# A change to a kernel

A Trainium2 kernel in raw Bass. Each change is traced through the code before it is run; then its result is given, and at the end why.

## The inputs

From the reference program:

~~~python
kernel_name = 'mk_decoder_postln_d1_seqx_r8_ef5c97'
~~~

The reference program's inputs, by name, type and shape:

~~~text
x: float32 [32, 128, 128]
ctx_1024: float32 [32, 77, 128]
L0_attn_in_proj_w: float32 [772, 128]
L0_attn_conv_w: float32 [512, 1, 4]
L0_attn_conv_b: float32 [512]
L0_attn_norm_w: float32 [256]
L0_attn_out_proj_w: float32 [128, 256]
L0_attn_dt_bias: float32 [4]
L0_attn_A_log: float32 [4]
L0_attn_D_param: float32 [4]
L0_xattn_Wq: float32 [128, 128]
L0_xattn_bq: float32 [128]
L0_xattn_Wk: float32 [128, 128]
L0_xattn_bk: float32 [128]
L0_xattn_Wv: float32 [128, 128]
L0_xattn_bv: float32 [128]
L0_ffn_keys: float32 [16, 128]
L0_ffn_w1: float32 [16, 512, 128]
L0_ffn_b1: float32 [16, 512]
L0_ffn_w2: float32 [16, 128, 512]
L0_ffn_b2: float32 [16, 128]
L0_ffn_rw: float32 [16, 128]
L0_ffn_rb: float32 [16]
~~~

## The kernel

This version passes the check below. Parts that the changes do not touch are left out, as marked.

~~~python
from contextlib import ExitStack
import numpy as np
import concourse.bass as bass
from concourse import mybir
F32 = mybir.dt.float32
F32R = mybir.dt.float32r
F16 = mybir.dt.float16
BF16 = mybir.dt.bfloat16
I32 = mybir.dt.int32
U32 = mybir.dt.uint32
ALU = mybir.AluOpType
ACT = mybir.ActivationFunctionType
AX_X = mybir.AxisListType.X
PE, ACTE, SPE = mybir.EngineType.PE, mybir.EngineType.Activation, mybir.EngineType.SP
P = 128
SEQS, L, D = 32, 128, 128
TOKENS = SEQS * L
LC = 77
HEADS, HD = 4, 64
INNER = HEADS * HD
CONV = INNER + 2 * P
TAPS = 4
PLAIN, TAPPED = (0, 1), (2, 3)
E, TOPK, FF = 16, 4, 512
NF = FF // P
EPS = 1e-5
GT = 4
GROUPS = SEQS // GT
GTOK = GT * L
PADT = 132
OFF = TAPS - 1
# ... lines 32 to 43 left out
ROWS_RING, WD_RING, Y_RING, HID_RING = 8, 28, 16, 3
# ... lines 45 to 48 left out
MULTIPLES = TOKENS // P
ROW_W = 130
W_COL, DST_COL = 128, 129
W_SCALE = 64.0
# ... lines 53 to 59 stand in the diff
WORDS = PLANNED // WORD
def decoder_layer(nc, x, xT, ctxT, in_wT, conv_w, conv_wc, conv_b, norm_w, out_wT, dt_bias, a_log, d_param,
                  wq, bq, wk, bk, wv, bv, keysT, w1T, b1T, w2T, b2, rwT, rb, out):
    with ExitStack() as ctx:
# ... lines 64 to 68 left out
        def sem(name):
            if name not in sems:
                sems[name] = ctx.enter_context(nc.semaphore(name))
            return sems[name]
        def wait(eng, name, count):
            if not (isinstance(count, int) and count <= 0):
                eng.wait_ge(sem(name), count)
        def wait_load(eng, name, g, p):
            if p is None:
                wait(eng, name, 16 * g + 16)
            else:
                wait(eng, name, 8 * (g - p) + 16)
# ... lines 81 to 83 left out
        ident = sb("ident", [P, P])
        ident16 = sb("ident16", [P, P], F16)
        causal = sb("causal", [P, P])
        after = sb("after", [P, P], F32R)
# ... lines 88 to 101 left out
        conv_hi = sb("conv_hi", [P, TAPS, CONV], F32R)
        conv_lo = sb("conv_lo", [P, TAPS, CONV], F32R)
        z_hi = sb("z_hi", [P, INNER], F32R)
        z_lo = sb("z_lo", [P, INNER], F32R)
        convb = sb("convb", [P, 4])
        convb_half = sb("convb_half", [P, 4])
        tap_w = sb("tap_w", [P, 4, TAPS])
        tap_half = sb("tap_half", [P, 4, TAPS])
        out_wn = sb("out_wn", [P, 2, D])
        normw = sb("normw", [P, 2])
        dcol = sb("dcol", [P, 2])
        d_diag = sb("d_diag", [P, 2, P])
        dtb = sb("dtb", [P, HEADS])
        alog = sb("alog", [P, HEADS])
        a_exp = sb("a_exp", [P, HEADS])
        wq_s = sb("wq_s", [P, D])
        wk_s = sb("wk_s", [P, D])
        wv_n = sb("wv_n", [P, D])
        bq_s = sb("bq_s", [P, 1])
        bk_s = sb("bk_s", [P, 1])
        bv_n = sb("bv_n", [P, D])
        keys_s = sb("keys_s", [P, E])
        rw_s = sb("rw_s", [P, E])
        rb_s = sb("rb_s", [P, E])
        keys_sq = sb("keys_sq", [P, E])
        route_w = sb("route_w", [P, E])
# ... lines 128 to 137 left out
        b2_16 = sb("b2_16", [P, E, D], F16)
# ... lines 139 to 141 left out
        def take(*shape):
            n = int(np.prod(shape))
            v = arena[:, used["at"]:used["at"] + n]
            used["at"] += n
            assert used["at"] <= ARENA, used["at"]
            if len(shape) == 2:
                v = v.rearrange("p (a b) -> p a b", b=shape[1])
            if len(shape) == 3:
# ... lines 150 to 157 stand in the diff
        after_f = take(P)
        before_f = take(P)
        out_w = take(2, D)
        wv_s = take(D)
        bv_s = take(D)
# ... lines 163 to 167 left out
        z_gate = take(GT, INNER)
        xdt = take(GT, INNER)
        cb_masked = take(GT, L)
        decay = [take(HEADS, L) for _ in range(2)]
        gatedT = take(GT, 2, P)
        res1 = take(GT, D)
        x1_at = used["at"]
        x1 = [take(GT, D) for _ in range(2)]
        junk = take(INNER)
# ... lines 177 to 212 left out
        dta = sb("dta", [P, 3, SEQS * HEADS])
        dta_g = [sb(f"dta_g{p}", [P, 3, GT * HEADS]) for p in range(2)]
        xT_g = [sb(f"xT_g{p}", [P, GT, L]) for p in range(2)]
        x_hi = [sb(f"x_hi{p}", [P, GT, PADT], F32R) for p in range(2)]
        x_lo = [sb(f"x_lo{p}", [P, GT, PADT], F32R) for p in range(2)]
# ... lines 218 to 228 left out
        b2_stage = rows[0][0:1, :, :, :].rearrange("p t k w -> p (t k w)")[:, 0:E * D]
        b2_lo = rows[1][0:1, :, :, :].rearrange("p t k w -> p (t k w)")[:, 0:E * D // 2].bitcast(F16)
# ... lines 231 to 269 left out
        pad_at = sb("pad_at", [1, E], I32)
        banks = [bank(f"bank{n}") for n in range(8)]
        front, segs, mids = banks[0:2], banks[2:4], banks[4:6]
# ... lines 273 to 279 stand in the diff
            ("v", 1), ("z0", 0), ("seg0", 0), ("seg1", 0), ("x1_T", 1), ("ranks", 2), ("early_counts", 3), ("z1", 0), ("q", 1),
            ("cb", 0), ("scores", 1), ("seg2", 0), ("turn_x", 0), ("seg3", 0), ("prob_T", 1), ("y0", 0))
        ACT_ORDER = (
            ("sumsq", 1), ("first_tap2", 0), ("first_tap3", 0), ("gate_T_out", 1), ("norm1", 2),
            ("w2_high", 2), ("split_x", -1), ("x2_T_out", 2), ("silu0", 0), ("row_high", 2), ("silu1", 0),
            ("tap_tanh2", 0), ("norm0", 1), ("tap_tanh3", 0), ("k_out", 1), ("x1_T_out", 1), ("top_exp", 2),
# ... lines 286 to 292 stand in the diff
            ("x_low", -1), ("mix2", 0), ("gate0", 0), ("mix3", 0), ("res2", 1))
        POOL_ORDER = (
            ("norm_b", 2), ("adt0", 0), ("norm_y", 1), ("send2", 3), ("norm_a", 1), ("send3", 3), ("adt1", 0),
            ("send0", 2), ("send1", 2))
        FIRST_LOOPED = 3
        def group_loop(eng, parts_of, order):
            def iteration(g, p):
                for part, lag in order:
                    if isinstance(g, int) and not 0 <= g - lag < GROUPS:
                        continue
                    parts_of[part](g - lag, (p - lag) % 2)
            for g in range(FIRST_LOOPED):
                iteration(g, g % 2)
            with eng.Fori(FIRST_LOOPED // 2, (GROUPS - 1) // 2) as i:
                iteration(2 * i + 1, 1)
                iteration(2 * i + 2, 0)
            iteration(GROUPS - 1, (GROUPS - 1) % 2)
            for g in range(GROUPS, GROUPS + 3):
                iteration(g, g % 2)
# ... lines 312 to 348 left out
        def w_half(layer, e, hl):
            if layer == 0:
                return (w1_hi, w1_lo)[hl][:, bass.ds(e, 1), :, :].rearrange("p e f m -> p (e f) m")
# ... lines 352 to 360 stand in the diff
            at = read_plan(pad_at, first, E // 2, engine, E * REGION - STEP)
            for e in range(E // 2):
                eng.dma_start(rows_dram[bass.ds(at[e], P), :], pad_rows[:, 0, :]).then_inc(sem("padded"), 16)
        @block.sync
# ... lines 365 to 388 stand in the diff
            load(wq_s[:, :], wq)
            load(wk_s[:, :], wk)
# ... lines 391 to 396 stand in the diff
                    wait(sp, "x_lo", g - 1)
                    load(xT_g[p][:, :, :], xT3[:, bass.ds(GT * g, GT), :], f"xT_loaded{p}")
                if isinstance(g, int) and g <= 1:
                    arena_free(sp)
                wait(sp, "res1", GT * (g - 1))
                sp.dma_start(x_tok[p], x[bass.ds(GT * g, GT), :, :].rearrange("s l d -> l s d")
                             ).then_inc(sem(f"x_loaded{p}"), 16)
            def load_ctx(g, p):
                wait(sp, "v_proj", g - 1)
                wait(sp, "k_proj", g - 1)
                sp.dma_start(ctx_s[p][:, :, 0:LC],
                             ctxT[:, bass.ds(GT * g, GT), :]).then_inc(sem(f"ctx_loaded{p}"), 16)
            def load_w(wT, first):
                def run(c, p):
                    for n in range(2):
                        wait(sp, "w_low", 4 * c + first + n - 1)
# ... lines 413 to 422 stand in the diff
            def load_block(j, cols, at):
                r, n = j % ROWS_RING, len(range(STEP)[cols])
                halves = rows_dram[bass.ds(at, n), 0:D].bitcast(F16).rearrange("r (a d) -> r a d", a=2)
                sp.dma_start(xgT[r][:, :, cols], halves, transpose=True).then_inc(sem(f"xg_loaded{r}"), 16)
                sp.dma_start(row_wd[j % WD_RING][:, cols.start // P:cols.stop // P, :],
                             rows_dram[bass.ds(at, n), W_COL:ROW_W].rearrange("(i p) w -> p i w", p=P)
                             ).then_inc(sem(f"xg_loaded{r}"), 16)
            def load_unit(first):
# ... lines 431 to 434 left out
                for j in range(first, first + len(rows_at)):
                    if j == ROWS_RING // 2:
                        sp.wait_ge(sem("w_low"), 2 * E)
                    if j >= ROWS_RING:
                        sp.wait_ge(sem("up"), 2 * (j - ROWS_RING) + 2)
                    if j >= WD_RING:
                        sp.wait_ge(parts_sem(j - WD_RING), parts_landed(j - WD_RING))
                    width = STEP // len(rows_at[j - first])
                    for h, at in enumerate(rows_at[j - first]):
                        load_block(j, slice(h * width, (h + 1) * width), at)
                    m = j + 3
                    if m < STEPS and two_experts(m):
                        for e, place in zip(ex[m - first], staged_at(m)):
                            sp.dma_start(place, w_all[:, bass.ds(e, 1), :].rearrange("p e w -> p (e w)")
# ... lines 449 to 453 left out
            sp.wait_ge(sem("padded"), 16 * E)
            for p in range(2):
                sp.wait_ge(sem(f"rows_sent{p}"), 16 * GT * TOPK * GROUPS // 2 + 16)
            sp.wait_ge(sem("plan"), N_PLAN)
# ... lines 458 to 460 left out
            sp.wait_ge(sem("counts"), 2)
            for p in range(2):
                sp.wait_ge(sem(f"x2_stored{p}"), 16 * (GROUPS // 2))
# ... lines 464 to 466 left out
            for j in range(STEPS - BATCH * BATCH_SEMS, STEPS, BATCH):
                sp.wait_ge(parts_sem(j), parts_landed(j))
            for f in range(GROUPS):
                if f >= PART_BUFS:
                    sp.wait_ge(sem("sum"), 2 * (f - PART_BUFS + 1))
                sp.dma_start(parts[f % PART_BUFS].rearrange("p t k d -> p (t k d)"), parts_v[f, :, :]
                             ).then_inc(sem(f"parts_loaded{f % PART_BUFS}"), 16)
            for p in range(2):
                sp.wait_ge(sem(f"stored{p}"), 16 * (GROUPS // 2))
        @block.gpsimd
        def _(pool):
            pool.memset(ident[:, :], 0.0).then_inc(sem("const0"), 1)
# ... lines 479 to 485 left out
            pool.memset(b2_16[:, :, :], 0.0).then_inc(c, 1)
# ... lines 487 to 491 left out
            for p in range(2):
                pool.memset(x_hi[p][:, :, :].bitcast(F32), 0.0).then_inc(c, 1)
                pool.memset(x_lo[p][:, :, :].bitcast(F32), 0.0).then_inc(c, 1)
# ... lines 495 to 531 left out
            def inv_sqrt(n, src, name_in, count, name_out, done_count):
                wait(pool, name_in, count)
                pool.tensor_tensor(var_e[n][:, :], src, eps4[:, :], ALU.add).then_inc(sem(name_out + "_e"), 1)
# ... lines 535 to 549 left out
            def send_rows(c_, p, t):
# ... lines 551 to 553 left out
                wait(pool, "dst", 2 * c_ + 1)
# ... lines 555 to 561 left out
            group_loop(pool, {"adt0": lambda g, p: spread_adt(g, p, 0),
# ... lines 563 to 565 left out
            def send_parts(j):
                pool.wait_ge(sem("y_scaled"), j + 1)
                gate()
                for h in range(HALVES):
                    dst = row_wd[j % WD_RING][:, h, 1:2].bitcast(U32)
                    pool.indirect_dma_start(parts_dram, bass.IndirectOffsetOnAxis(ap=dst, axis=0),
                                            y_s[j % Y_RING][:, h, :], None, bounds_check=limit, oob_is_err=False
                                            ).then_inc(parts_sem(j), 16)
            for j in range(STEPS):
                send_parts(j)
            for f in range(GROUPS):
# ... lines 577 to 597 stand in the diff
                def run(g, p):
                    if isinstance(g, int) and g == 0 and c == PLAIN[0]:
                        arena_free(act)
                    if c == PLAIN[0]:
                        wait(act, "y", GT * g)
                    wait(act, "conv", len(PLAIN) * g + PLAIN.index(c) + 1)
                    act.activation(xbc[:, c, :], front[c % 2][:, :], ACT.Identity, bias=convb_half[:, c:c + 1])
                    wait(act, "bc", len(TAPPED) * (g - 1) + TAPPED.index(c + 2) + 1)
                    act.activation(th[c % 2], front[c % 2][:, :], ACT.Tanh, bias=convb_half[:, c:c + 1]
                                   ).then_inc(sem("conv_tanh"), 1)
                return run
            def first_tap(c):
                def run(g, p):
                    if isinstance(g, int) and g == 0:
                        arena_free(act)
                    wait(act, "y", GT * g)
                    wait(act, "proj", len(TAPPED) * g + TAPPED.index(c) + 1)
                    act.activation(xbc[:, c, :], segs[c % 2][:, :], ACT.Identity, bias=convb_half[:, c:c + 1],
                                   scale=tap_half[:, c, TAPS - 1:TAPS]).then_inc(sem("first_tap"), 1)
                return run
            def tap_tanh(c):
                def run(g, p):
                    wait(act, f"taps{c}", (TAPS - 1) * (g + 1))
                    wait(act, "xbc", len(PLAIN) * g + PLAIN.index(c - 2) + 1)
                    act.activation(th[c % 2], xbc[:, c, :], ACT.Tanh).then_inc(sem("tap_tanh"), 1)
                return run
            def z_tanh(h):
                def run(g, p):
                    wait(act, "gatedT_ps", 2 * g)
                    wait(act, "sumsq", GT * g)
                    wait(act, "z_proj", 2 * g + h + 1)
# ... lines 629 to 632 left out
            def decays(t):
                def run(g, p):
                    wait(act, "seg", GT * g + t + 1)
                    wait(act, "y", GT * g + t - 1)
                    act.activation(decay[t % 2], segs[t % 2][:, :].rearrange("p (h l) -> p h l", h=HEADS),
                                   ACT.Exp).then_inc(sem("decay"), 1)
# ... lines 639 to 658 left out
            def x1_T(b, p):
                wait(act, "x1T_ps", b + 1)
                wait(act, "q_proj", b)
                act.activation(x1T_s[:, :], late[0][:, :], ACT.Copy).then_inc(sem("x1T"), 1)
# ... lines 663 to 666 left out
            def softmax(b, p):
# ... lines 668 to 670 left out
                for t in range(GT):
                    act.activation(prob[:, t, :], late[0][:, t * LC:(t + 1) * LC], ACT.Exp,
                                   bias=neg_max[:, t:t + 1], accum_out=prob_sum[:, t:t + 1]
                                   ).then_inc(sem("prob"), 1)
            def prob_T(b, p):
                wait(act, "probT_ps", b + 1)
                wait(act, "attended", b)
                act.activation(probT[0:LC, :, :], late[1][0:LC, :].rearrange("p (t l) -> p t l", t=GT),
                               ACT.Copy).then_inc(sem("probT"), 1)
            def x2_T(c, p):
                wait(act, "x2T_ps", c + 1)
# ... lines 682 to 687 stand in the diff
                               ).then_inc(sem("row_high"), 1)
                act.dma_start(x2_dram[bass.ds(c, 1), :, :].rearrange("o p n -> (o p) n"),
                              x2[p][:, :, :].rearrange("p t d -> p (t d)")).then_inc(sem(f"x2_stored{p}"), 16)
# ... lines 691 to 696 left out
            def norm0(g, p):
                wait(act, "x1T_ps", g - 1)
                wait(act, "res2", GT * (g - 1))
                normalise(0, g, res1, x1[p], "x1")
            def norm1(b, p):
                if not isinstance(b, int) or b >= 2:
# ... lines 703 to 706 left out
            def w_high(first):
                def run(c, p):
                    for n in range(2):
                        act.wait_ge(sem(f"w_loaded{n}"), 16 * (2 * c + first // 2 + 1))
                        act.activation(w_half(first, 2 * c + n, 0), w_stage[n][:, :].rearrange(
                            "p (f m) -> p f m", m=P), ACT.Copy, scale=W_SCALE).then_inc(sem("w_high"), 1)
                return run
            def top_exp(c, p):
                wait(act, "top_diff", c + 1)
                wait(act, "row_w", c)
                act.activation(e4[:, :, :], d4[:, :, :], ACT.Exp).then_inc(sem("top_exp"), 1)
# ... lines 718 to 728 left out
            def gelus(j, ex):
                p = j % 2
                wait(act, "hid_low", 2 * (j - 1))
                for f in range(NF):
# ... lines 733 to 741 left out
                    if f == 1:
                        wait(act, "down", j - HID_RING + 1)
                        act.wait_ge(sem("hidden"), NF * j + 2)
                        act.activation(hid16[j % HID_RING][:, 0:2, 0, :], hid[p][:, 0:2, :], ACT.Copy
# ... lines 746 to 753 left out
            def norm_out(f, p):
                act.wait_ge(sem("neg_mean"), f + 1)
                if not isinstance(f, int) or f >= 2:
# ... lines 757 to 766 left out
        @block.vector
        def _(dve):
            v = nc.vector
# ... lines 770 to 800 stand in the diff
            v.tensor_tensor(dt3[:, 0, :, :], dtv, dtb[:, :].unsqueeze(1).to_broadcast([P, SEQS, HEADS]), ALU.add
                            ).then_inc(sem("dt_done"), 1)
# ... lines 803 to 809 stand in the diff
            dve.wait_ge(sem("dt_done"), 4)
            v.scalar_tensor_tensor(dtw[:, 6, :], dtw[:, 5, :], 0.0, dtw[:, 2, :], ALU.is_equal, ALU.mult
                                   ).then_inc(sem("dt_done"), 1)
            v.tensor_scalar(dtw[:, 7, :], dtw[:, 5, :], 1e-30, None, ALU.max).then_inc(sem("dt_done"), 1)
            dve.wait_ge(sem("dt_done"), 6)
            v.reciprocal(dtw[:, 5, :], dtw[:, 7, :]).then_inc(sem("dt_done"), 1)
            dve.wait_ge(sem("dt_done"), 7)
            v.tensor_tensor(dtw[:, 7, :], dtw[:, 5, :], dtw[:, 2, :], ALU.mult).then_inc(sem("dt_done"), 1)
            dve.wait_ge(sem("dt_done"), 8)
            dve.wait_ge(sem("dt_act"), 3)
            v.tensor_tensor(dtw[:, 5, :], dtw[:, 7, :], dtw[:, 4, :], ALU.mult).then_inc(sem("dt_done"), 1)
            dve.wait_ge(sem("dt_done"), 9)
            v.tensor_tensor(dtw[:, 7, :], dtw[:, 5, :], dtw[:, 6, :], ALU.add).then_inc(sem("dt_done"), 1)
            dve.wait_ge(sem("dt_done"), 10)
# ... lines 824 to 830 stand in the diff
            dve.wait_ge(sem("dt_done"), 12)
            v.tensor_copy(dta[:, 1, :].bitcast(F32R), dtw[:, 1, :]).then_inc(sem("dt_done"), 1)
# ... lines 833 to 849 stand in the diff
                              ).then_inc(sem("dta_g"), 1)
            def silu(c):
                def run(g, p):
                    wait(dve, "conv_tanh", len(PLAIN) * g + PLAIN.index(c) + 1)
# ... lines 854 to 856 left out
            def taps(c):
                def run(g, p):
                    wait(dve, "first_tap", len(TAPPED) * g + TAPPED.index(c) + 1)
                    out_all = xbc[:, c, :].rearrange("p (t l) -> p t l", t=GT)
                    raw = segs[c % 2][:, :].rearrange("p (t l) -> p t l", t=GT)
                    for n, j in enumerate(range(TAPS - 2, -1, -1)):
                        late_by = TAPS - 1 - j
                        wait(dve, f"taps{c}", (TAPS - 1) * g + n)
                        v.scalar_tensor_tensor(out_all[:, :, late_by:L], raw[:, :, 0:L - late_by],
                                               tap_half[:, c, j:j + 1], out_all[:, :, late_by:L], ALU.mult, ALU.add
                                               ).then_inc(sem(f"taps{c}"), 1)
                return run
            def tapped_silu(c):
                def run(g, p):
                    wait(dve, "tap_tanh", len(TAPPED) * g + TAPPED.index(c) + 1)
# ... lines 872 to 881 left out
            def times_dt(g, p):
# ... lines 883 to 888 left out
                for h in range(2):
                    wait(dve, "x_turned", 2 * g + h + 1)
                    dtc = dta_g[p][:, 0, 2 * HEADS * h:2 * HEADS * (h + 1)]
                    v.tensor_tensor(xdt[:, 2 * h:2 * h + 2, :].rearrange("p t (h n) -> p (t h) n", n=HD),
                                    front[h][:, :].rearrange("p (a n) -> p a n", n=HD),
                                    dtc.unsqueeze(2).to_broadcast([P, 2 * HEADS, HD]), ALU.mult
                                    ).then_inc(sem("xdt"), 1)
            def mask_cb(g, p):
                wait(dve, "cb", g + 1)
                v.tensor_tensor(cb_masked, mids[0][:, :].rearrange("p (t l) -> p t l", t=GT),
                                causal[:, :].unsqueeze(1).to_broadcast([P, GT, L]), ALU.mult
                                ).then_inc(sem("cb_masked"), 1)
            def mix(t):
                def run(g, p):
                    wait(dve, "cb_masked", g + 1)
# ... lines 904 to 934 left out
            def residual1(g, p):
# ... lines 936 to 939 left out
                for t in range(GT):
                    v.scalar_tensor_tensor(res1[:, t, :], mids[1][:, t * D:(t + 1) * D], rstd[2][:, t:t + 1],
                                           x_tok[p][:, t, :], ALU.mult, ALU.add).then_inc(sem("res1"), 1)
# ... lines 943 to 974 left out
            def top_experts(c, p):
# ... lines 976 to 993 left out
                v.tensor_tensor(d4[:, :, :], top8[:, :, 0:TOPK], top8[:, :, 0:1].to_broadcast([P, GT, TOPK]),
                                ALU.subtract).then_inc(sem("top_diff"), 1)
            def chosen(c, p):
                wait(dve, "idx8", c + 1)
                v.tensor_copy(idx_f[:, :, :], idx8[:, :, 0:TOPK]).then_inc(sem("choice"), 1)
                wait(dve, "dst", 2 * c)
                v.tensor_scalar(rows[p][:, :, :, DST_COL].bitcast(U32),
                                dst_of[p][:, :].rearrange("p (t k) -> p t k", k=TOPK), 0.0, None, ALU.add
                                ).then_inc(sem("dst"), 1)
                v.tensor_scalar(dst_of[1 - p][:, :], dst_of[p][:, :], float(GTOK * TOPK), None, ALU.add
                                ).then_inc(sem("dst"), 1)
# ... lines 1005 to 1015 left out
            def weights(c, p):
# ... lines 1017 to 1058 left out
            def early_plan(c, p):
                if not isinstance(c, int) or c != EARLY_GROUPS - 1:
# ... lines 1061 to 1068 left out
                planned(v.tensor_tensor(scratch[:, :, 0:n], cnt[:, :].unsqueeze(2).to_broadcast([1, E, n]),
                                        full.unsqueeze(1).to_broadcast([1, E, n]), ALU.is_gt))
# ... lines 1071 to 1073 left out
                planned(v.tensor_tensor(taken_early[:, 0:E], early_upto[:, 1:E + 1], early_upto[:, 0:E], ALU.subtract))
                planned(v.tensor_scalar(per_early, taken_early[:, 0:E], -float(STEP), float(REGION),
                                        ALU.mult, ALU.add))
                planned(v.tensor_tensor(scratch, early_upto[:, 1:E + 1].unsqueeze(1).to_broadcast([1, EARLY, E]),
                                        step_no[:, 0:EARLY].unsqueeze(2).to_broadcast([1, EARLY, E]), ALU.is_le))
                planned(v.tensor_reduce(step_ef[:, 0:EARLY], scratch, AX_X, ALU.add))
                planned(v.tensor_tensor(scratch, scratch, per_early.unsqueeze(1).to_broadcast([1, EARLY, E]), ALU.mult))
                planned(v.tensor_reduce(row_f[:, 0:EARLY], scratch, AX_X, ALU.add))
                planned(v.scalar_tensor_tensor(row_f[:, 0:EARLY], step_no[:, 0:EARLY], float(STEP),
                                               row_f[:, 0:EARLY], ALU.mult, ALU.add))
# ... lines 1084 to 1090 stand in the diff
                       | {f"xbc{c}": silu(c) for c in PLAIN} | {f"taps{c}": taps(c) for c in TAPPED}
                       | {f"bc{c}": tapped_silu(c) for c in TAPPED} | {f"z_gate{h}": z_gates(h) for h in range(2)}
                       | {f"mix{t}": mix(t) for t in range(GT)} | {f"gate{h}": gates(h) for h in range(2)}, DVE_ORDER)
# ... lines 1094 to 1099 left out
            def plan_blocks():
                planned(v.scalar_tensor_tensor(left, taken_early[:, 0:E], -float(STEP), cnt[:, :], ALU.mult, ALU.add))
                planned(v.tensor_tensor(over, left.unsqueeze(2).to_broadcast([1, E, MULTIPLES]),
                                        multiples[:, :].unsqueeze(1).to_broadcast([1, E, MULTIPLES]), ALU.is_gt))
# ... lines 1104 to 1109 left out
            def plan_taken():
                summed_upto(pairs_upto[:, 1:E + 1], n_pairs, before_e)
                planned(v.tensor_scalar(pairs_upto, pairs_upto, float(LATER), None, ALU.min))
                planned(v.tensor_tensor(n_taken[:, 0:E], pairs_upto[:, 1:E + 1], pairs_upto[:, 0:E], ALU.subtract))
# ... lines 1114 to 1160 left out
            def scaled(j):
# ... lines 1162 to 1202 left out
            def neg_means(f, p):
                dve.wait_ge(sem("mv2"), f + 1)
                dve.wait_ge(sem("rstd2"), f + 1)
                if not isinstance(f, int) or f >= 2:
# ... lines 1207 to 1209 left out
            def summed(f, p):
                sum_parts(f, p)
                if not isinstance(f, int) or f >= 1:
# ... lines 1213 to 1218 left out
        def _(pe):
# ... lines 1220 to 1224 left out
            pe.wait_ge(sem("xT_loaded"), 64)
            pe.wait_ge(sem("in_w_loaded"), 16)
            for n in range(SEQS):
# ... lines 1228 to 1234 stand in the diff
                        wait(pe, "x_hi", g + 1)
                        wait(pe, "x_lo", g + 1)
                    wait(pe, "xdt", 2 * (g - 1) + c % 2 + 1)
                    ps = front[c % 2][:, :]
                    w = slice(c * P, (c + 1) * P)
                    for j in range(TAPS):
                        ins = three(ps, conv_hi[:, j, w], conv_lo[:, j, w], x_hi[p][:, :, j:j + L],
                                    x_lo[p][:, :, j:j + L], start=(j == 0), stop=(j == TAPS - 1))
                    ins.then_inc(sem("conv"), 1)
                return run
            def project(c):
                def run(g, p):
                    wait(pe, "x_hi", g + 1)
                    wait(pe, "x_lo", g + 1)
                    wait(pe, "decay", GT * g - 1 + c % 2)
                    w = slice(c * P, (c + 1) * P)
                    three(segs[c % 2][:, :], conv_hi[:, TAPS - 1, w], conv_lo[:, TAPS - 1, w],
                          x_hi[p][:, :, OFF:OFF + L], x_lo[p][:, :, OFF:OFF + L]).then_inc(sem("proj"), 1)
                return run
            def z_proj(h):
                def run(g, p):
                    wait(pe, "conv_tanh", len(PLAIN) * g + h + 1)
                    for t in (2 * h, 2 * h + 1):
                        ins = three(front[h][:, (t % 2) * INNER:(t % 2 + 1) * INNER],
                                    x_hi[p][:, t, OFF:OFF + L], x_lo[p][:, t, OFF:OFF + L],
                                    z_hi[:, :], z_lo[:, :])
                    ins.then_inc(sem("z_proj"), 1)
                return run
            def turn_x(g, p):
                if isinstance(g, int) and g == 0:
                    pe.wait_ge(sem("keys_sq"), 1)
                    mm(late[1][:, 0:E], ones[:, :], keys_sq[:, :], start=True, stop=True).then_inc(sem("keys_norm"), 1)
                    arena_free(pe)
                wait(pe, "xbc", len(PLAIN) * (g + 1))
# ... lines 1269 to 1276 left out
            def segments(t):
                def run(g, p):
                    wait(pe, "adt", 4 * g + 2 * (t // 2) + 2)
                    wait(pe, "decay", GT * g + t - 1)
                    if t < 2:
                        wait(pe, f"taps{TAPPED[t]}", (TAPS - 1) * (g + 1))
# ... lines 1283 to 1287 left out
            def pair_products(g, p):
                wait(pe, "bc", len(TAPPED) * (g + 1))
# ... lines 1290 to 1294 left out
            def outputs(t):
                def run(g, p):
                    wait(pe, "xdt", 2 * g + t // 2 + 1)
                    if t == 0:
                        wait(pe, "res1", GT * g)
                    if t == 2:
                        wait(pe, "cb_masked", g + 1)
# ... lines 1302 to 1395 left out
            def early_counts(c, p):
                if isinstance(c, int) and c == EARLY_GROUPS - 1:
                    pe.wait_ge(sem("carry"), EARLY_GROUPS)
                    pe.wait_ge(sem("xdt"), 2 * GROUPS)
# ... lines 1400 to 1414 left out
            pe.wait_ge(sem("b2_moved"), 16)
# ... lines 1416 to 1479 left out
def kernel(x, ctx_1024, L0_attn_in_proj_w, L0_attn_conv_w, L0_attn_conv_b, L0_attn_norm_w, L0_attn_out_proj_w,
# ... lines 1481 to 1489 left out
    (xx, cc, inw, cw, cb, nw, ow, dtb, al, dp, wq, bq, wk, bk, wv, bv, keys, w1, b1, w2, b2, rw, rb) = a
    laid = dict(
        x=xx, xT=xx.reshape(TOKENS, D).T, ctxT=cc.transpose(2, 0, 1), in_wT=inw.T,
        conv_w=cw.reshape(CONV, TAPS).T.reshape(-1), conv_wc=cw.reshape(4, P, TAPS).transpose(1, 0, 2), conv_b=cb.reshape(4, P).T, norm_w=nw.reshape(2, P).T,
        out_wT=ow.T.reshape(2, P, D).transpose(1, 0, 2), dt_bias=dtb, a_log=al, d_param=dp,
        wq=wq, bq=bq.reshape(P, 1), wk=wk, bk=bk.reshape(P, 1), wv=wv, bv=bv, keysT=keys.T,
        w1T=w1.transpose(2, 0, 1), b1T=b1.reshape(E, NF, P).transpose(2, 0, 1),
        w2T=w2.reshape(E, D, NF, P).transpose(3, 0, 2, 1).reshape(P, E, NF * D), b2=b2.reshape(1, E * D), rwT=rw.T, rb=rb)
# ... lines 1498 to 1507 left out
~~~

## The check

Each version is built for the chip and then run in the instruction-level simulator with its race detector on. The run must end, and the outputs must be finite and agree with the reference within bounds. A version can fail by a data race, a semaphore race, a deadlock, NaN or inf, wrong values, a read of memory that it has not written, or a refusal by the build. The simulator fills memory that was never written with NaN and refuses most reads of bytes that still belong to an earlier tile.

## Change 1, to the kernel above

~~~diff
--- before.py
+++ after.py
@@ -53,7 +53,8 @@
 SKIP_DST = 1 << 20
 NORM_FACT = float(1.0 / np.sqrt(np.float32(D)))
 N_CONST = 26
-N_WEIGHTS = 20
+N_WEIGHTS = 18
+PLAIN_W = len(PLAIN) * P
 N_SCALED = 9
 EARLY_PLANNED, PADS_PLANNED, N_PLAN = 18, 21, 57
 WORD = 4
@@ -150,8 +151,8 @@
                 v = v.rearrange("p (a b c) -> p a b c", b=shape[1], c=shape[2])
             return v
         in_w = take(CONV + INNER + HEADS)
-        conv_wb = take(TAPS, CONV)
-        conv_f = take(TAPS, CONV)
+        conv_wb = take(TAPS, PLAIN_W)
+        conv_f = take(TAPS, PLAIN_W)
         z_half = take(INNER)
         xT_all = take(SEQS, L)
         dtw = take(8, SEQS * HEADS)
@@ -273,7 +274,7 @@
         late = banks[6:8]
         block = ctx.enter_context(nc.Block())
         LOADS = (
-            ("load_x", -1), ("load_ctx", 0), ("load_w1", 1), ("load_w2", 1))
+            ("load_x", -1), ("load_ctx", 0), ("b2_move", 0), ("load_w1", 1), ("load_w2", 1))
         PE_ORDER = (
             ("y1", 1), ("attended", 2), ("y2", 1), ("y3", 1), ("proj2", 0), ("proj3", 0), ("gate_T0", 1),
             ("gate_T1", 1), ("conv0", 0), ("mixed", 1), ("x2_T", 2), ("conv1", 0), ("logits", 2), ("k", 1),
@@ -286,7 +287,7 @@
             ("z_tanh0", 0), ("z_tanh1", 0), ("q_out", 1), ("decay0", 0), ("decay1", 0), ("softmax", 1),
             ("prob_T_out", 1), ("decay2", 0), ("w1_high", 1), ("decay3", 0))
         DVE_ORDER = (
-            ("gate1", 1), ("dt", 0), ("w1_low", 2), ("shift1", 2), ("taps2", 0), ("taps3", 0), ("w2_low", 2),
+            ("gate1", 1), ("dt", 0), ("b2", 0), ("w1_low", 2), ("shift1", 2), ("taps2", 0), ("taps3", 0), ("w2_low", 2),
             ("res1", 1), ("xbc0", 0), ("top", 2), ("shift0", 1), ("v_out", 1), ("xbc1", 0), ("chosen", 2),
             ("bc2", 0), ("bc3", 0), ("slots", 2), ("weight", 2), ("positions", 2), ("z_gate0", 0),
             ("z_gate1", 0), ("neg_max", 1), ("early_plan", 3), ("cb_masked", 0), ("mix0", 0), ("xdt", 0), ("mix1", 0),
@@ -352,9 +353,8 @@
             return w2_16[:, bass.ds(e, 1), :, hl, :].rearrange("p e f m -> p (e f) m")
         def arena_free(eng):
             eng.wait_ge(sem("dt_proj"), 1)
-            eng.wait_ge(sem("masks_and_mixer"), 4)
+            eng.wait_ge(sem("masks_and_mixer"), 5)
             eng.wait_ge(sem("dt_done"), 14)
-            eng.wait_ge(sem("masks_and_mixer"), 2)
             eng.wait_ge(sem("scaled"), N_SCALED)
         def pad_experts(eng, engine, first):
             eng.wait_ge(sem("plan"), PADS_PLANNED)
@@ -365,24 +365,15 @@
         def _(sp):
             def load(dst, src, name="weights"):
                 sp.dma_start(dst, src).then_inc(sem(name), 16)
+            load(conv_wb, conv_w.rearrange("(j c) -> j c", j=TAPS)[:, 0:PLAIN_W].partition_broadcast(P), "conv_w_loaded")
             for q in range(4):
                 n = SEQS // 4
                 load(xT_all[:, n * q:n * q + n, :],
                      xT[:, n * L * q:n * L * (q + 1)].rearrange("d (s l) -> d s l", l=L), "xT_loaded")
-            load(conv_wb.rearrange("p j c -> p (j c)"), conv_w.partition_broadcast(P), "conv_w_loaded")
             xT3 = xT.rearrange("d (s l) -> d s l", l=L)
-            load(xT_g[0][:, :, :], xT3[:, 0:GT, :], "xT_loaded0")
-            load(dtb[:, :], dt_bias.partition_broadcast(P))
-            load(alog[:, :], a_log.partition_broadcast(P))
             load(convb[:, :], conv_b)
             load(tap_w[:, :, :], conv_wc)
-            load(out_w, out_wT)
             load(normw[:, :], norm_w)
-            for h in range(HEADS):
-                load(dcol[HD * (h % 2):HD * (h % 2) + HD, h // 2:h // 2 + 1],
-                     d_param[h:h + 1].partition_broadcast(HD))
-            load(wv_s, wv)
-            load(bv_s, bv.partition_broadcast(P))
             load(keys_s[:, :], keysT)
             load(rw_s[:, :], rwT)
             load(rb_s[:, :], rb.partition_broadcast(P))
@@ -391,6 +382,9 @@
             load(bq_s[:, :], bq)
             load(bk_s[:, :], bk)
             load(b1_s[:, :, :], b1T)
+            for h in range(HEADS):
+                load(dcol[HD * (h % 2):HD * (h % 2) + HD, h // 2:h // 2 + 1],
+                     d_param[h:h + 1].partition_broadcast(HD))
             load(b2_stage, b2, "b2_loaded")
             def load_x(g, p):
                 if not isinstance(g, int) or g > 0:
@@ -413,10 +407,12 @@
                         load(w_stage[n][:, :], wT[:, bass.ds(2 * c + n, 1), :].rearrange("d e f -> d (e f)"),
                              f"w_loaded{n}")
                 return run
+            def move_b2(g, p):
+                if isinstance(g, int) and g == 1:
+                    sp.wait_ge(sem("b2_split"), 2)
+                    load(b2_16[1:2, :, :].rearrange("p e d -> p (e d)"), b2_lo, "b2_moved")
             load_x(0, 0)
-            sp.wait_ge(sem("b2_split"), 2)
-            load(b2_16[1:2, :, :].rearrange("p e d -> p (e d)"), b2_lo, "b2_moved")
-            group_loop(sp, {"load_x": load_x, "load_w1": load_w(w1T, 0), "load_w2": load_w(w2T, 2), "load_ctx": load_ctx}, LOADS)
+            group_loop(sp, {"b2_move": move_b2, "load_x": load_x, "load_w1": load_w(w1T, 0), "load_w2": load_w(w2T, 2), "load_ctx": load_ctx}, LOADS)
             for p in range(2):
                 sp.wait_ge(sem(f"rows_sent{p}"), 16 * GT * TOPK * EARLY_GROUPS // 2 + 16)
             sp.wait_ge(sem("plan"), EARLY_PLANNED)
@@ -577,21 +573,32 @@
                 inv_sqrt(f % TOTALS, mv[f % TOTALS][:, :, 1], "mv2", f + 1, "rstd2", f + 1)
         @block.scalar
         def _(act):
-            act.dma_start(in_w, in_wT).then_inc(sem("in_w_loaded"), 16)
+            def load(dst, src, name="weights"):
+                act.dma_start(dst, src).then_inc(sem(name), 16)
+            load(in_w, in_wT, "in_w_loaded")
+            load(xT_g[0][:, :, :], xT.rearrange("d (s l) -> d s l", l=L)[:, 0:GT, :], "xT_loaded0")
+            load(dtb[:, :], dt_bias.partition_broadcast(P), "dt_w_loaded")
+            load(alog[:, :], a_log.partition_broadcast(P), "dt_w_loaded")
+            load(out_w, out_wT)
+            load(wv_s, wv)
+            load(bv_s, bv.partition_broadcast(P))
             def split_x(g, p):
                 wait_load(act, f"xT_loaded{p}", g, p)
                 wait(act, "z_proj", 2 * (g - 1))
                 wait(act, "x_lo", g - 1)
                 act.activation(x_hi[p][:, :, OFF:OFF + L], xT_g[p][:, :, :], ACT.Copy).then_inc(sem("x_hi"), 1)
+            act.wait_ge(sem("dt_w_loaded"), 32)
+            act.activation(a_exp[:, :], alog[:, :], ACT.Exp).then_inc(sem("dt_act"), 1)
             act.wait_ge(sem("constants"), N_CONST)
-            act.wait_ge(sem("mixer_w"), 2 + len(TAPPED))
-            act.activation(conv_hi[:, :, :], conv_f, ACT.Copy).then_inc(sem("mixer_high"), 1)
             split_x(0, 0)
             act.wait_ge(sem("mixer_w"), 1)
             act.activation(z_hi[:, :], z_half, ACT.Copy).then_inc(sem("mixer_high"), 1)
+            act.activation(conv_hi[:, TAPS - 1, PLAIN_W:CONV], in_w[:, INNER + PLAIN_W:INNER + CONV], ACT.Copy
+                           ).then_inc(sem("mixer_high"), 1)
+            act.wait_ge(sem("mixer_w"), 2)
+            act.activation(conv_hi[:, :, 0:PLAIN_W], conv_f, ACT.Copy).then_inc(sem("mixer_high"), 1)
             act.wait_ge(sem("dt_done"), 2)
             act.activation(dtw[:, 2, :], dtw[:, 1, :], ACT.Exp).then_inc(sem("dt_act"), 1)
-            act.activation(a_exp[:, :], alog[:, :], ACT.Exp).then_inc(sem("dt_act"), 1)
             act.wait_ge(sem("dt_done"), 3)
             act.activation(dtw[:, 4, :], dtw[:, 3, :], ACT.Ln).then_inc(sem("dt_act"), 1)
             def silu(c):
@@ -682,6 +689,8 @@
                 wait(act, "logits", c)
                 act.activation(x2T_s[:, :], late[0][:, :], ACT.Copy).then_inc(sem("x2T"), 1)
             def row_high(c, p):
+                if isinstance(c, int) and c == 0:
+                    act.wait_ge(sem("b2_moved"), 16)
                 wait(act, "x2", c + 1)
                 act.wait_ge(sem(f"rows_sent{p}"), 8 * GT * TOPK * (c - p) + 16)
                 act.activation(rows[p][:, :, 0, 0:D // 2].bitcast(F16), x2[p][:, :, :], ACT.Copy
@@ -770,31 +779,27 @@
             dve.wait_ge(sem("in_w_loaded"), 16)
             dve.wait_ge(sem("conv_w_loaded"), 16)
             v.tensor_scalar(z_half, in_w[:, 0:INNER], 0.5, None, ALU.mult).then_inc(sem("mixer_w"), 1)
-            v.scalar_tensor_tensor(conv_f, conv_wb, 0.5, in_w[:, INNER:INNER + CONV].unsqueeze(1).to_broadcast(
-                [P, TAPS, CONV]), ALU.mult, ALU.mult).then_inc(sem("mixer_w"), 1)
-            dve.wait_ge(sem("mixer_w"), 2)
-            for c in TAPPED:
-                v.tensor_copy(conv_f[:, TAPS - 1, c * P:(c + 1) * P], in_w[:, INNER + c * P:INNER + (c + 1) * P]
-                              ).then_inc(sem("mixer_w"), 1)
+            v.scalar_tensor_tensor(conv_f, conv_wb, 0.5, in_w[:, INNER:INNER + PLAIN_W].unsqueeze(1).to_broadcast(
+                [P, TAPS, PLAIN_W]), ALU.mult, ALU.mult).then_inc(sem("mixer_w"), 1)
             dve.wait_ge(sem("constants"), N_CONST)
             v.tensor_copy(after[:, :], after_f).then_inc(sem("masks_and_mixer"), 1)
             v.tensor_copy(before16[:, :], before_f).then_inc(sem("masks_and_mixer"), 1)
+            def x_low(g, p):
+                wait(dve, "x_hi", g + 1)
+                wait(dve, "z_proj", 2 * (g - 1))
+                v.tensor_tensor(x_lo[p][:, :, OFF:OFF + L], xT_g[p][:, :, :],
+                                x_hi[p][:, :, OFF:OFF + L].bitcast(F32), ALU.subtract).then_inc(sem("x_lo"), 1)
+            x_low(0, 0)
             dve.wait_ge(sem("mixer_high"), 1)
-            v.tensor_tensor(conv_lo[:, :, :], conv_f, conv_hi[:, :, :].bitcast(F32), ALU.subtract
+            v.tensor_tensor(z_lo[:, :], z_half, z_hi[:, :].bitcast(F32), ALU.subtract).then_inc(sem("masks_and_mixer"), 1)
+            dve.wait_ge(sem("mixer_high"), 2)
+            tapped = slice(PLAIN_W, CONV)
+            v.tensor_tensor(conv_lo[:, TAPS - 1, tapped], in_w[:, INNER + PLAIN_W:INNER + CONV],
+                            conv_hi[:, TAPS - 1, tapped].bitcast(F32), ALU.subtract).then_inc(sem("masks_and_mixer"), 1)
+            dve.wait_ge(sem("mixer_high"), 3)
+            v.tensor_tensor(conv_lo[:, :, 0:PLAIN_W], conv_f, conv_hi[:, :, 0:PLAIN_W].bitcast(F32), ALU.subtract
                             ).then_inc(sem("masks_and_mixer"), 1)
-            dve.wait_ge(sem("mixer_high"), 2)
-            v.tensor_tensor(z_lo[:, :], z_half, z_hi[:, :].bitcast(F32), ALU.subtract).then_inc(sem("masks_and_mixer"), 1)
-            dve.wait_ge(sem("weights"), 16 * N_WEIGHTS)
-            s = sem("scaled")
-            v.tensor_scalar(convb_half[:, :], convb[:, :], 0.5, None, ALU.mult).then_inc(s, 1)
-            v.tensor_scalar(tap_half[:, :, :], tap_w[:, :, :], 0.5, None, ALU.mult).then_inc(s, 1)
-            for c in range(2):
-                v.tensor_scalar(out_wn[:, c, :], out_w[:, c, :], normw[:, c:c + 1], None, ALU.mult).then_inc(s, 1)
-                v.tensor_scalar(d_diag[:, c, :], ident[:, :], dcol[:, c:c + 1], None, ALU.mult).then_inc(s, 1)
-            v.tensor_scalar(wv_n[:, :], wv_s, NORM_FACT, None, ALU.mult).then_inc(s, 1)
-            v.tensor_scalar(bv_n[:, :], bv_s, NORM_FACT, None, ALU.mult).then_inc(s, 1)
-            v.scalar_tensor_tensor(route_w[:, :], keys_s[:, :], 2.0, rw_s[:, :], ALU.mult, ALU.add).then_inc(s, 1)
-            v.tensor_tensor(keys_sq[:, :], keys_s[:, :], keys_s[:, :], ALU.mult).then_inc(sem("keys_sq"), 1)
+            dve.wait_ge(sem("dt_w_loaded"), 32)
             dve.wait_ge(sem("dt_proj"), 1)
             dtv = late[0][:, 0:SEQS * HEADS].rearrange("p (s h) -> p s h", h=HEADS)
             dt3 = dtw.rearrange("p n (s h) -> p n s h", h=HEADS)
@@ -803,7 +808,7 @@
             dve.wait_ge(sem("dt_done"), 1)
             v.scalar_tensor_tensor(dtw[:, 1, :], dtw[:, 0, :], -1.0, dtw[:, 0, :], ALU.mult, ALU.min
                                    ).then_inc(sem("dt_done"), 1)
-            dve.wait_ge(sem("dt_act"), 1)
+            dve.wait_ge(sem("dt_act"), 2)
             v.tensor_scalar(dtw[:, 3, :], dtw[:, 2, :], 1.0, None, ALU.add).then_inc(sem("dt_done"), 1)
             dve.wait_ge(sem("dt_done"), 3)
             v.tensor_scalar(dtw[:, 5, :], dtw[:, 3, :], -1.0, None, ALU.add).then_inc(sem("dt_done"), 1)
@@ -824,7 +829,6 @@
             v.scalar_tensor_tensor(dta[:, 0, :], dtw[:, 0, :], 0.0, dtw[:, 7, :], ALU.max, ALU.add
                                    ).then_inc(sem("dt_done"), 1)
             dve.wait_ge(sem("dt_done"), 11)
-            dve.wait_ge(sem("dt_act"), 2)
             v.scalar_tensor_tensor(dt3[:, 1, :, :], dta[:, 0, :].rearrange("p (s h) -> p s h", h=HEADS), -1.0,
                                    a_exp[:, :].unsqueeze(1).to_broadcast([P, SEQS, HEADS]), ALU.mult, ALU.mult
                                    ).then_inc(sem("dt_done"), 1)
@@ -833,17 +837,25 @@
             dve.wait_ge(sem("dt_done"), 13)
             v.tensor_tensor(dta[:, 2, :].bitcast(F32R), dtw[:, 1, :], dta[:, 1, :], ALU.subtract
                             ).then_inc(sem("dt_done"), 1)
-            dve.wait_ge(sem("b2_loaded"), 16)
-            b2_hi = b2_16[0:1, :, :].rearrange("p e d -> p (e d)")
-            v.tensor_scalar(b2_hi, b2_stage, W_SCALE, None, ALU.mult).then_inc(sem("b2_split"), 1)
-            dve.wait_ge(sem("b2_split"), 1)
-            v.scalar_tensor_tensor(b2_lo, b2_stage, W_SCALE, b2_hi, ALU.mult, ALU.subtract).then_inc(sem("b2_split"), 1)
-            def x_low(g, p):
-                wait(dve, "x_hi", g + 1)
-                wait(dve, "z_proj", 2 * (g - 1))
-                v.tensor_tensor(x_lo[p][:, :, OFF:OFF + L], xT_g[p][:, :, :],
-                                x_hi[p][:, :, OFF:OFF + L].bitcast(F32), ALU.subtract).then_inc(sem("x_lo"), 1)
-            x_low(0, 0)
+            dve.wait_ge(sem("weights"), 16 * N_WEIGHTS)
+            s = sem("scaled")
+            v.tensor_scalar(convb_half[:, :], convb[:, :], 0.5, None, ALU.mult).then_inc(s, 1)
+            v.tensor_scalar(tap_half[:, :, :], tap_w[:, :, :], 0.5, None, ALU.mult).then_inc(s, 1)
+            for c in range(2):
+                v.tensor_scalar(out_wn[:, c, :], out_w[:, c, :], normw[:, c:c + 1], None, ALU.mult).then_inc(s, 1)
+                v.tensor_scalar(d_diag[:, c, :], ident[:, :], dcol[:, c:c + 1], None, ALU.mult).then_inc(s, 1)
+            v.tensor_scalar(wv_n[:, :], wv_s, NORM_FACT, None, ALU.mult).then_inc(s, 1)
+            v.tensor_scalar(bv_n[:, :], bv_s, NORM_FACT, None, ALU.mult).then_inc(s, 1)
+            v.scalar_tensor_tensor(route_w[:, :], keys_s[:, :], 2.0, rw_s[:, :], ALU.mult, ALU.add).then_inc(s, 1)
+            v.tensor_tensor(keys_sq[:, :], keys_s[:, :], keys_s[:, :], ALU.mult).then_inc(sem("keys_sq"), 1)
+            def split_b2(g, p):
+                if not (isinstance(g, int) and g == 1):
+                    return
+                dve.wait_ge(sem("b2_loaded"), 16)
+                b2_hi = b2_16[0:1, :, :].rearrange("p e d -> p (e d)")
+                v.tensor_scalar(b2_hi, b2_stage, W_SCALE, None, ALU.mult).then_inc(sem("b2_split"), 1)
+                dve.wait_ge(sem("b2_split"), 1)
+                v.scalar_tensor_tensor(b2_lo, b2_stage, W_SCALE, b2_hi, ALU.mult, ALU.subtract).then_inc(sem("b2_split"), 1)
             def group_dt(g, p):
                 wait(dve, "adt", 4 * (g - 1))
                 v.tensor_copy(dta_g[p][:, :, :], dta[:, :, bass.ds(GT * HEADS * g, GT * HEADS)]
@@ -1084,7 +1096,7 @@
                 planned(v.tensor_scalar(step_row[:, 0:EARLY], row_f[:, 0:EARLY], float(E * REGION), None, ALU.min))
                 plan_words(0, EARLY // WORD, words[:, 0:EARLY // WORD, :])
                 assert n_plan[0] == EARLY_PLANNED
-            group_loop(dve, {"early_plan": early_plan, "dt": group_dt, "x_low": x_low, "xdt": times_dt, "cb_masked": mask_cb, "res1": residual1,
+            group_loop(dve, {"early_plan": early_plan, "dt": group_dt, "b2": split_b2, "x_low": x_low, "xdt": times_dt, "cb_masked": mask_cb, "res1": residual1,
                              "shift0": shift_of(0), "shift1": shift_of(1), "v_out": v_out, "neg_max": row_max, "res2": residual2,
                              "w1_low": w_low(0), "w2_low": w_low(2), "top": top_experts, "chosen": chosen,
                              "weight": weights, "slots": slots, "positions": positions}
@@ -1228,7 +1240,7 @@
                 ins = mm(late[0][:, HEADS * n:HEADS * (n + 1)], xT_all[:, n, :], in_w[:, INNER + CONV:],
                          start=True, stop=True)
             ins.then_inc(sem("dt_proj"), 1)
-            pe.wait_ge(sem("masks_and_mixer"), 4)
+            pe.wait_ge(sem("masks_and_mixer"), 5)
             def conv(c):
                 def run(g, p):
                     if c == PLAIN[0]:
~~~

### Trace

1. Hunks in order.
- Constants: `N_WEIGHTS` goes 20→18, `PLAIN_W` = 256 is new.
- Arena: `conv_wb` and `conv_f` shrink from 4×512 to 4×256 words, so later first-phase offsets drop by 2048 words.
- Orders: `b2_move` enters `LOADS`, `b2` enters `DVE_ORDER` after `dt`.
- `arena_free`: `masks_and_mixer` 4→5, the redundant wait for 2 goes.
- SP: `conv_wb` load moves first and is sliced; `xT_g[0]`, `dtb`, `alog`, `out_w`, `wv_s`, `bv_s` leave; `dcol` moves later; the b2 move becomes a loop part.
- ACT: gains those loads, `dt_w_loaded`, an early `a_exp`, and three `mixer_high` steps; `row_high` waits for `b2_moved`.
- DVE: `x_low(0, 0)` moves early, the mixer split is reordered, the scaled block moves after the dt chain, and the b2 split leaves the prologue for iteration 1.
- PE: waits for `masks_and_mixer` 5.

2. Weight counts. SP loads under `weights`: convb, tap_w, normw, keys, rw, rb, wq, wk, bq, bk, b1, four dcol = 15. ACT adds out_w, wv_s, bv_s. The total is 18, and `16 * N_WEIGHTS` needs every increment, so two issuing queues do no harm there. `dt_w_loaded` gets dtb and alog; both waits ask for 32, the full total.

3. Is `xT_loaded0` now ambiguous, fed by ACT's first load and SP's later ones? `load_x(2, 0)` waits for `x_lo` 1, which follows `x_hi` 1, which follows ACT's wait for 16. The later increments are ordered after that wait.

4. Convolution weights. Plain channels 0 and 1 are columns 0:256, and `conv` reads every tap there. Channels 2 and 3 are columns 256:512, and `project` reads only tap 3. ACT writes `conv_hi[:, TAPS - 1, PLAIN_W:CONV]` from `in_w` and `conv_hi[:, :, 0:PLAIN_W]` from `conv_f`; DVE writes matching `conv_lo` parts. Taps 0 to 2 of the tapped columns stay unwritten, but no printed matmul reads them. Tap 3 previously held the unscaled `in_w` copy, so values agree. ACT's read of `in_w` has no direct load wait, but `mixer_w` 1 comes from a DVE instruction behind `in_w_loaded` 16.

5. Mixer counters. `mixer_w`: z_half 1, conv_f 2; ACT waits for 1, then 2. `mixer_high`: z_hi 1, tapped 2, plain 3; DVE waits for 1, 2, 3 in that order. `masks_and_mixer`: after, before16, z_lo, two conv_lo parts = 5, matching PE and `arena_free`. `x_low(0, 0)` waits for `x_hi` 1, and ACT produces that before it waits for `mixer_w`. No cycle.

6. dt_act: a_exp 1, Exp 2, Ln 3. DVE waits for 2 before `dtw[:, 3, :]`, which covers both Exp and `a_exp`; the later wait for 3 covers Ln. The removed wait for 2 near `dt_done` 11 is covered earlier.

7. Arena reuse. First-phase readers finish behind `dt_proj`, five mixer steps, `dt_done` 14 and nine scaled steps. ACT's `in_w` read lies behind `mixer_high` 3, hence behind the fifth mixer step. `first_tap` and `silu0` call `arena_free` at group 0, as does `load_x`. The second-phase layout is partly left out; no printed writer lacks a chain.

8. b2 in the loop. In iteration 1 DVE runs `split_b2` near its start, and SP runs load_x(2), load_ctx(1), then the move. `load_x(2)` waits for `res1` 4, which DVE makes later in iteration 1, after the split. ACT's `row_high(0)` in iteration 2 waits for `b2_moved` 16. No cycle. Does a write to `rows[1]` beat the move's read? `chosen(1)` on DVE in iteration 3 goes through top and logits for group 1, which need ACT's `x2T` 2, issued after `row_high(0)`. `b2_stage` in `rows[0]` is read only by DVE, before that. Closed.

9. Now the waits lost with the removed b2 block. The dt chain ends with `v.tensor_tensor(dta[:, 2, :].bitcast(F32R), dtw[:, 1, :], dta[:, 1, :], ALU.subtract` incrementing `dt_done` to 14. Formerly DVE next did `b2_hi`, then `dve.wait_ge(sem("b2_split"), 1)`, a wait on a later instruction of its own in-order queue; that proved the `dta[:, 2]` write finished. That wait is now in `split_b2`.

10. What follows `dt_done` 14 now? `dve.wait_ge(sem("weights"), 16 * N_WEIGHTS)`, which only DMAs raise, then nine scaled instructions and `keys_sq`, none waiting on a DVE counter. Then iteration 0 opens: `gate1` has lag 1 and is skipped, `dt` runs `group_dt(0, 0)`. Its wait is `adt` at 4*(0-1) = -4, which `wait` drops. It reads `dta[:, :, 0:16]`, including row 2. `split_b2` comes after it and returns at g = 0.

11. Is any other proof available? The last DVE wait on its own counter is `dt_done` 13, which covers rows 0 and 1 but not row 2. The `x_low(0, 0)` wait moved ahead of the dt chain and was on ACT anyway. So writer and reader of `dta[:, 2, 0:16]` share an engine with no semaphore between them.

12. Does in-order issue save it? The Trainium skill's VectorE page says the DRAIN does not make a same-engine read-after-write safe and that a semaphore is treated as needed; it also measured that one intervening DVE op removes the stale read. Ten such ops stand here, so silicon values would probably be right. A race detector judges order by semaphores. The kernel's own style points that way: `mix` waits on `cb_masked`, `taps` on its own counter, and `chosen` on `dst` 2*c for a value written a whole group earlier on the same engine. Distance evidently does not excuse the wait.

13. Later groups: `group_dt(1, 1)` follows the DVE waits for `cb_masked` 1 in iteration 0, which cover `dta`. Only group 0 is exposed. `tap_half`, used by DVE `taps`, is covered through `first_tap`, since ACT passed `scaled` 9.

14. Remaining: the sliced `conv_w` broadcast gives [128, 4, 256], matching `conv_wb`; new engine operands are SBUF with equal shapes. Nothing points to a build refusal.

15. Weighing. Counts, layouts and loop movement hold. The one fault is the unordered read of `dta[:, 2]` by the first `group_dt`, present on every schedule because the order is fixed. Values would likely be right, so the failure expected is the detector's report of a data race. The doubt is whether the detector accepts ten intervening instructions on an in-order engine.

Verdict before the run: it fails with a data race (chance of passing: 32 in 100).

### Result

The version failed with a data race.

~~~text
RaceCondition: Single-core race (core 0)
READ(dta) without proper synchronization with prior op WRITE(dta) which is DVE instruction #22, but this READ is only synchronized with DVE instructions through #21.
Prior Instruction I-6918 : DVE TensorTensor wait:S[dt_done]>=13 out=[dt.float32r@dta_set+256:[[384, 128], [1, 128]]] in=[dt.float32@arena_set+7300:[[11430, 128], [1, 128]], dt.float32@dta_set+128:[[384, 128], [1, 128]]] op=AluOpType.subtract  update:S[dt_done]++1
Current Instruction I-6930 : DVE TensorCopy out=[dt.float32@dta_g0_set:[[48, 128], [1, 48]]] in=[dt.float32@dta_set:[[384, 128], [128, 3], [1, 16]]]  update:S[dta_g]++1
~~~

## Trying a fix

Steps 9 to 11 found this fault. DVE #22 in the message is the `subtract` into `dta[:, 2, :]`, issued behind `dt_done` 13; its own update makes 14. The READ into `dta_g0` is `group_dt(0, 0)`, proven only through #21. A repair needs a DVE wait for 14 before the loop.

~~~diff
--- before.py
+++ after.py
@@ -849,4 +849,5 @@
             v.scalar_tensor_tensor(route_w[:, :], keys_s[:, :], 2.0, rw_s[:, :], ALU.mult, ALU.add).then_inc(s, 1)
             v.tensor_tensor(keys_sq[:, :], keys_s[:, :], keys_s[:, :], ALU.mult).then_inc(sem("keys_sq"), 1)
+            dve.wait_ge(sem("dt_done"), 14)
             def split_b2(g, p):
                 if not (isinstance(g, int) and g == 1):
~~~

The wait stands after `keys_sq` and before the loop, so `group_dt(0, 0)` follows the write of all three `dta` rows. The count 14 is already used by `arena_free`, and its producer stands earlier on DVE, so no cycle arises. `tap_half` and the arena reads of the scaled block remain covered through ACT's `scaled` wait before `first_tap`. The remaining risk is a second fault around the moved b2 split or its `rows` staging, where some writers are left out. Chance of passing: 80 in 100.

The patched version passed the check.

The run confirms that DVE's wait for `dt_done` 14 orders the write of `dta[:, 2, :]` before `group_dt(0, 0)`, and that the check meets no second fault; the patched version was not run on a chip. The patch cures the fault and keeps the whole change. The try said that a repair needs a wait for 14, which is stricter than the rule: a DVE wait for `scaled` 1 before the loop should serve too (not run), since a later DVE instruction raises it, as `b2_split` 1 was raised. The same wait for 14 straight after the `subtract` would also order them, but would stand before the scaled block.

## Why change 1 failed

The rule behind the message is that a DVE read of what an earlier DVE instruction wrote needs a wait or an explicit drain that proves the write. Before the change `dve.wait_ge(sem("b2_split"), 1)` in the prologue gave that proof, since a later DVE instruction raised it. The Trainium skill's VectorE page says that AWS's compiler treats a same-engine read-after-write as needing a semaphore, yet in the cases measured there one intervening DVE op also removed the stale read. With ten here, harm on a chip is unlikely (not run).

The trace in hindsight. The forecast before the run was right. Steps 9 to 11 decided it, and they hold. The recount agrees: 18 weights, five `masks_and_mixer` increments, nine scaled instructions plus `keys_sq`. Step 8 leaned partly on left-out lines for top, logits and the other writers of `rows`, and step 7 on the left-out arena layout. The result settles the doubt in step 15: the checker does not accept ten intervening instructions on an in-order engine as ordering. The pass of the patched version shows that the check met no other fault; the chip values guessed in step 12 remain not run.

To carry over. When a block with a same-engine semaphore wait is moved out of a prologue, list every earlier write on that engine that the wait also proved finished, and check that each later reader still stands behind some wait that proves the write, either on a counter of its own engine or through another engine, as in step 13.
